# A change to a kernel

A Trainium2 kernel in raw Bass. Each change is traced through the code before it is run; then its result is given, and at the end why.

## The inputs

From the reference program:

~~~python
kernel_name = 'mk_macaron_d1_jaxref_r8_6f883d'
~~~

The reference program's inputs, by name, type and shape:

~~~text
L0_attn_x: float32 [8, 512, 128]
L0_attn_W_dq: float32 [64, 128]
L0_attn_W_uq: float32 [128, 64]
L0_attn_W_dkv: float32 [64, 128]
L0_attn_W_uk: float32 [128, 64]
L0_attn_W_uv: float32 [128, 64]
L0_attn_W_o: float32 [128, 128]
L0_ffn_wqkv: float32 [2, 128, 1536]
L0_ffn_q_scale: float32 [2, 64]
L0_ffn_k_scale: float32 [2, 64]
L0_ffn_wo: float32 [2, 512, 128]
L0_ffn_ln_g: float32 [2, 128]
L0_ffn_ln_b: float32 [2, 128]
L0_ffn_w1: float32 [2, 128, 682]
L0_ffn_b1: float32 [2, 682]
L0_ffn_w2: float32 [2, 341, 128]
L0_ffn_b2: float32 [2, 128]
~~~

## The kernel

This version passes the check below. Parts that the changes do not touch are left out, as marked.

~~~python
from contextlib import ExitStack
import numpy as np
import concourse.bass as bass
from concourse import mybir
F32 = mybir.dt.float32
F32R = mybir.dt.float32r
BF16 = mybir.dt.bfloat16
ALU = mybir.AluOpType
ACT = mybir.ActivationFunctionType
AX_X = mybir.AxisListType.X
P = 128
W = 64
# ... lines 13 to 44 left out
def macaron(nc, x, W_dq, W_uq, W_dkv, W_uk, W_uv, W_o, wqkv, q_scale, k_scale, wo, ln_g, ln_b,
# ... lines 46 to 58 left out
    with top:
# ... lines 60 to 69 left out
        BK = [PAIR[i // 2][:, i % 2, :] for i in range(8)]
        tab = sb("tab", [P, 2, 2, T])
        cst = sb("cst", [P, P + 1 + 32 + P])
        ident = cst[:, 0:P]
# ... lines 74 to 99 left out
        SQ = sb("SQ", [P, 4, 2, T])
# ... lines 101 to 107 left out
        XT = turned[:, 0:2, :]
        XTH, XTL = rounded[:, 0:4:2, :], rounded[:, 1:4:2, :]
        UM = turned[:, 6:8, :].rearrange("p b (t c) -> p b t c", c=P)
        HIGH, LOW = SQ[:, 0:2, :, :], SQ[:, 2:4, :, :]
# ... lines 112 to 126 left out
        with ExitStack() as scope:
# ... lines 128 to 149 left out
            with nc.Block() as block:
# ... lines 151 to 193 left out
                def _(act):
# ... lines 195 to 202 left out
                    for l in range(DEPTH):
                        for c in range(4):
                            nc.scalar.activation(halves(wqkv_h, l, c, True).bitcast(F32R), halves(wqkv_raw, l, c, False), ACT.Copy)
                        last = nc.scalar.activation(wqkv_h[:, l, 2 * NH * DH:].bitcast(F32R), wqkv_raw[:, l, 2 * NH * DH:], ACT.Copy)
                    last.then_inc(high, 1)
                    act.wait_ge(folded, DEPTH)
                    nc.scalar.activation(w1_h[:, :, :].bitcast(F32R), w1g[:, :, :], ACT.Copy).then_inc(high, 1)
                @block.tensor
                def _(pe):
                    pe.wait_ge(in_rows, ROWS)
                    pe.transpose(BK[7][:, 0:14], rows[:, :], ident[0:14, 0:14]).then_inc(mm, 1)
                    pe.wait_ge(in_small, SMALL)
                    pe.transpose(BK[0][0:QL, 0:P], uq[:, :], ident).then_inc(mm, 1)
                    pe.transpose(BK[1][:, 0:P], wom[:, :], ident).then_inc(mm, 1)
                    pe.wait_ge(columns, 1)
                    pe.wait_ge(in_b1, 16)
                    for c in range(3):
                        pe.transpose(BK[2][0:HCS[c], 16 * (c + 1):16 * (c + 1) + 2 * DEPTH],
                                     b1row[:, c * HC:c * HC + HCS[c]], ident[0:2 * DEPTH, 0:2 * DEPTH])
# ... lines 222 to 242 left out
                def _(dve):
# ... lines 244 to 261 left out
                    nc.vector.tensor_copy(identb[:, :], ident)
# ... lines 263 to 299 left out
        def attention_sems():
            S = {n: sem(n, "mla") for n in (
                "preset nm_zero fold_in fh_ok fl_ok xt_in xt_ok xh_ok xl_ok q_in k_in v_in qh_ok kh_ok ql_ok kl_ok rows_ok row_out vl_ok s_in nm_ok "
# ... lines 303 to 306 left out
        def put_batch(sp, S, b):
            sp.wait_ge(S["ql_ok"], b + 1)
            put_rows(sp, S, b, 0, 0, HIGH[:, 0, b % 2, :])
            put_rows(sp, S, b, 0, 1, HIGH[:, 0, b % 2, :])
            put_rows(sp, S, b, 0, 2, LOW[:, 0, b % 2, :])
            sp.wait_ge(S["kl_ok"], b + 1)
            put_rows(sp, S, b, 1, 0, HIGH[:, 1, b % 2, :])
            put_rows(sp, S, b, 1, 1, LOW[:, 1, b % 2, :])
            put_rows(sp, S, b, 1, 2, HIGH[:, 1, b % 2, :])
# ... lines 316 to 320 left out
        def ffn_phase(load, store, used, attention=False):
            with ExitStack() as scope:
# ... lines 323 to 347 left out
                A, qs_in, ks_in = attention_sems()
# ... lines 349 to 352 left out
                with nc.Block() as block:
                    @block.sync
                    def _(sp):
# ... lines 356 to 369 left out
                        def values(u):
# ... lines 371 to 398 left out
                        def attention_loads():
                            sp.wait_ge(S["ad_ok"], 4 * NU)
                            sp.dma_start(fold3.rearrange("p s e -> p (s e)"), folded_d).then_inc(A["fold_in"], 16)
                        def attention_rows():
                            sp.wait_ge(A["rows_ok"], 1)
                            for e in range(2):
                                put_rows(sp, A, e, 0, 3, LAST[:, 0, :])
                                put_rows(sp, A, e, 1, 3, LAST[:, 1, :])
                            put_batch(sp, A, 0)
# ... lines 408 to 412 left out
                        def run(task, u, *args):
                            if live(u):
                                task(u, *args)
                        for n in range(-3, NU + 4):
# ... lines 417 to 421 left out
                            run(values, n - 1)
# ... lines 423 to 429 left out
                    def _(pe):
# ... lines 431 to 435 left out
                        def tokens(u, k):
# ... lines 437 to 440 left out
                            for t in range(NT):
                                last = pe.transpose(BK[k][:, t * P:(t + 1) * P], U[:, t, :], ident)
# ... lines 443 to 455 left out
                        def values(u, t, k):
# ... lines 457 to 491 left out
                        def turn_max(u, g, k):
                            pe.wait_ge(S["mx_ok"], 2 * u + g + 1)
                            claim(k, "cb_ok", 2 * u + g + 1)
                            pe.transpose(BK[k][0:64, 0:P], MX[:, :, :], ident).then_inc(S["mt_in"], 1)
# ... lines 496 to 508 left out
                        def attend(u, j, k):
                            pe.wait_ge(S["ex_ok"], 8 * u + 4 * (j // 2) + 4)
                            pe.wait_ge(S["v1_ok"], 32 * (u + 1))
                            claim(k, "ot_ok", 4 * u + j + 1)
                            for w in range(T // W):
                                for e in range(2):
                                    h = 2 * j + e
                                    last = nc.tensor.matmul(BK[k][e * W:(e + 1) * W, w * W:(w + 1) * W],
                                                            (V1, V0)[w % 2][:, w // 2, h * DH:(h + 1) * DH],
                                                            PT[:, j // 2, h % 4, w * W:(w + 1) * W],
                                                            start=True, stop=True, skip_group_check=True)
                            last.then_inc(S["pv_in"], 1)
                        def join(u, k):
                            pe.wait_ge(S["ot_ok"], 4 * (u + 1))
                            claim(k, "z1_ok", u + 1)
                            for j in range(CH):
                                last = nc.tensor.matmul(BK[k][:, :], wo_s[:, u // NB, j, :], OT[:, j, :],
                                                        start=(j == 0), stop=(j == CH - 1))
                            last.then_inc(S["wo_in"], 1)
                        def center(u, k):
                            pe.wait_ge(S["z1_ok"], u + 1)
                            claim(k, "s2_ok", u + 1)
                            nc.tensor.matmul(BK[k][:, :], cent, Z[:, u % NB, 0:T], start=True,
                                             stop=True).then_inc(S["dt_in"], 1)
                        def variance(u, k):
                            pe.wait_ge(S["s2_ok"], u + 1)
                            claim(k, "vv_ok", u + 1)
                            for t in range(NT):
                                last = nc.tensor.matmul(BK[k][32 * t:32 * t + 32, 0:P], mean32[:, :],
                                                        SQ2[:, t * P:(t + 1) * P], start=True, stop=True,
                                                        skip_group_check=True)
                            last.then_inc(S["var_in"], 1)
                        def hidden(u, e, c, k):
                            l = u // NB
                            pe.wait_ge(S["hnl_ok"], u + 1)
                            claim(k, ("glu_ok", "ge_ok")[e], 3 * u + c + 1)
                            o = e * HID + c * HC
                            for n, (w, h) in enumerate(((w1_h, HNH), (w1_h, HNL), (w1_l, HNH))):
                                last = nc.tensor.matmul(BK[k][0:HCS[c], :], w[:, l, o:o + HCS[c]].bitcast(F32R),
                                                        h[:, :].bitcast(F32R), start=(n == 0), stop=(n == 2))
                            last.then_inc(S[("w1a_in", "w1g_in")[e]], 1)
                        def outward(u, k):
                            pe.wait_ge(S["glu_ok"], 3 * (u + 1))
                            claim(k, "z2_ok", u + 1)
                            for c in range(3):
                                last = nc.tensor.matmul(BK[k][:, :], w2_s[0:HCS[c], u // NB, c, :], GL[0:HCS[c], c, :],
                                                        start=(c == 0), stop=(c == 2))
                            last.then_inc(S["w2_in"], 1)
                        def back(u, k):
                            b = u - NB
                            if b < 0:
                                return
                            pe.wait_ge(S["z2_ok"], u + 1)
                            claim(k, "x_ok", b + 1)
                            for t in range(NT):
                                last = pe.transpose(BK[k][:, t * P:(t + 1) * P], U[:, t, :], ident)
                            last.then_inc(S["zT_in"], 1)
                        def run(task, u, *args):
                            if live(u):
                                task(u, *args)
                        def attention_tokens():
# ... lines 570 to 583 stand in the diff
                        for n in range(-3, NU + 4):
                            run(add_max, n - 2, 1)
                            run(norms, n - 1, 7)
                            run(attend, n - 2, 0, 6)
                            run(sums, n - 2, 1, 4)
                            run(back, n - 4, 7)
                            run(tokens, n, 7)
                            if attention and n == NU + 1:
# ... lines 592 to 607 stand in the diff
                            run(project, n, 1)
                            run(hidden, n - 3, 1, 2, 7)
                            run(variance, n - 2, 6)
                            run(turn_max, n - 1, 0, 7)
                            run(hidden, n - 3, 0, 0, 6)
                            run(add_max, n - 1, 0)
                            run(hidden, n - 3, 0, 1, 7)
                            run(hidden, n - 3, 0, 2, 6)
                            run(project, n, 2)
                            run(scores, n - 1, 1)
                            run(sums, n - 1, 0, 7)
                            run(project, n, 3)
                            run(turn_max, n - 1, 1, 7)
                            run(outward, n - 3, 6)
                    @block.scalar
                    def _(act):
                        chain = [0]
                        def link(ins):
                            chain[0] += 1
                            ins.then_inc(S["ach"], 1)
                            act.wait_ge(S["ach"], chain[0])
                        def high(u):
                            b = u % NB
                            if u < NB:
                                act.wait_ge(S["z0_ok"], u + 1)
                            else:
                                act.wait_ge(S["z2_ok"], u - NB + 1)
                            if u >= 1:
                                act.wait_ge(S["v_in"], 4 * u)
                                act.wait_ge(S["pr_in"], 4 * u)
                            nc.scalar.activation(HTH[:, :].bitcast(F32R), Z[:, b, 0:T], ACT.Copy).then_inc(S["hth_ok"], 1)
                        def square_a(u, m):
                            act.wait_ge(S["pr_in"], 4 * u + m + 1)
                            if u >= 1:
                                act.wait_ge(S["ss_in"], u)
                            nc.scalar.activation(SQ[:, m, 0, :], BK[4][:, :], ACT.Square).then_inc(S["sa_ok"], 1)
                        def square_b(u, m):
                            act.wait_ge(S["nb_ok"], 4 * u + m + 1)
                            if u >= 1:
                                act.wait_ge(S["ss_in"], u)
                            nc.scalar.activation(SQ[:, m, 1, :], BK[5][:, :], ACT.Square).then_inc(S["sb_ok"], 1)
                        def values(u, t, k):
                            act.wait_ge(S["v_in"], 4 * u + t + 1)
                            if u >= 1:
                                act.wait_ge(S["pv_in"], 4 * u)
                            nc.scalar.activation(V0[:, t, :], BK[k][:, :], ACT.Copy).then_inc(S["ve_ok"], 1)
                        def norms(u):
                            act.wait_ge(S["cl_ok"], u + 1)
                            if u >= 1:
                                for m in range(4):
                                    act.wait_ge(S[f"r_in{m}"], 64 * u)
                            link(nc.scalar.activation(RN[:, :], VN[:, :], ACT.Ln))
                            nc.scalar.activation(RN[:, :], RN[:, :], ACT.Exp, scale=-0.5).then_inc(S["rl_ok"], 1)
                        def softmax_exp(u, g):
                            if u >= 1:
                                act.wait_ge(S["pv_in"], 4 * (u - 1) + 2 * g + 2)
                                act.wait_ge(S["dd_in"], 2 * (u - 1) + g + 1)
                            for i in range(4):
                                act.wait_ge(S["ca_in"], 8 * u + 4 * g + i + 1)
                                nc.scalar.activation(PT[:, g, i, :], BK[i][:, :], ACT.Exp).then_inc(S["ex_ok"], 1)
                        def sums(u, g, k):
                            n = 2 * u + g
                            act.wait_ge(S["dd_in"], n + 1)
                            if n >= 1:
                                act.wait_ge(S["d_out"], 16 * n)
                            nc.scalar.activation(DR[:, :], BK[k][:, :], ACT.Ln).then_inc(S["dn_ok"], 1)
                            act.wait_ge(S["dn_ok"], n + 1)
                            nc.scalar.activation(DR[:, :], DR[:, :], ACT.Exp, scale=-1.0).then_inc(S["dl_ok"], 1)
                        def square_c(u, k):
                            act.wait_ge(S["dt_in"], u + 1)
                            if u >= 1:
                                act.wait_ge(S["hnl_ok"], u)
                                act.wait_ge(S["var_in"], u)
                            nc.scalar.activation(DC[:, :], BK[k][:, :], ACT.Copy)
                            nc.scalar.activation(SQ2[:, :], BK[k][:, :], ACT.Square).then_inc(S["s2_ok"], 1)
                        def variance(u):
                            act.wait_ge(S["vv_ok"], u + 1)
                            if u >= 1:
                                act.wait_ge(S["rv_out"], 16 * u)
                            link(nc.scalar.activation(RV[:, :], VV[:, :], ACT.Ln))
                            nc.scalar.activation(RV[:, :], RV[:, :], ACT.Exp, scale=-0.5).then_inc(S["vl_ok"], 1)
                        def high_hidden(u):
                            act.wait_ge(S["hn_ok"], u + 1)
                            if u >= 1:
                                act.wait_ge(S["w1g_in"], 3 * u)
                                act.wait_ge(S["w1a_in"], 3 * u)
                            nc.scalar.activation(HNH[:, :].bitcast(F32R), DC[:, :], ACT.Copy).then_inc(S["hnh_ok"], 1)
                        def gate(u, c, k):
                            act.wait_ge(S["w1g_in"], 3 * u + c + 1)
                            if u >= 1:
                                act.wait_ge(S["w2_in"], u)
                            nc.scalar.activation(GL[0:HCS[c], c, :], BK[k][0:HCS[c], :], ACT.Gelu,
                                                 bias=b1_s[0:HCS[c], u // NB, 1, c:c + 1]).then_inc(S["ge_ok"], 1)
                            if c == 2:
                                nc.scalar.preload_act_table_set("natural_log_exp_and_others")
                        def run(task, u, *args):
                            if live(u):
                                task(u, *args)
                        def attention_tokens():
                            act.wait_ge(A["fold_in"], 16)
                            act.wait_ge(S["ca_in"], 8 * NU)
                            nc.scalar.activation(fold_h.bitcast(F32R), fold3[:, 0:2, :], ACT.Copy).then_inc(A["fh_ok"], 1)
                            act.wait_ge(A["xt_ok"], 1)
                            act.wait_ge(S["v_in"], 4 * NU)
                            act.wait_ge(S["pr_in"], 4 * NU)
                            nc.scalar.activation(XTH[:, 0, :].bitcast(F32R), XT[:, 0, :], ACT.Copy).then_inc(A["xh_ok"], 1)
                        def attention_rows():
# ... lines 715 to 721 stand in the diff
                            run(square_b, n - 1, 3)
                            run(softmax_exp, n - 2, 1)
                            run(norms, n - 1)
                            run(sums, n - 2, 1, 4)
                            if attention and n == NU + 1:
                                attention_tokens()
                            run(gate, n - 3, 0, 5)
                            if attention and n == NU + 1:
# ... lines 730 to 738 stand in the diff
                            run(square_c, n - 2, 6)
                            run(square_a, n, 1)
                            run(gate, n - 3, 2, 7)
                            run(square_b, n, 1)
                            run(variance, n - 2)
                            run(softmax_exp, n - 1, 0)
                            run(square_a, n, 2)
                            run(square_b, n, 2)
                            run(sums, n - 1, 0, 7)
                            run(square_a, n, 3)
                    @block.vector
                    def _(dve):
                        chain = [0]
                        def link(ins):
                            chain[0] += 1
                            ins.then_inc(S["dch"], 1)
                            dve.wait_ge(S["dch"], chain[0])
                        def statistics(u):
                            if u >= NB:
                                return
                            if load:
                                dve.wait_ge(x_in[u], 16)
                            for t in range(NT):
                                norm_stats(dve, S, u * NT + t)
                        def tokens(u):
                            if u >= NB:
                                return
                            if u >= 1:
                                dve.wait_ge(S["uT_in"], u)
                            for t in range(NT):
                                norm_apply(dve, S, u * NT + t, U[:, t, :])
                        def arrive(u, k):
                            if u >= NB:
                                return
                            dve.wait_ge(S["uT_in"], u + 1)
                            nc.vector.tensor_copy(Z[0:W, u, 0:T], BK[k][0:W, :])
                            nc.vector.tensor_copy(Z[W:P, u, 1:T + 1], BK[k][W:P, :]).then_inc(S["z0_ok"], 1)
                        def rotate(u, m, z):
                            l, e = u // NB, m % 2
                            q = cols[:, 6 + 4 * e + 2 * l + z:7 + 4 * e + 2 * l + z]
                            if z == 1:
                                dve.wait_ge(S["pr_in"], 4 * u + m + 1)
                                if 4 * u + m >= 1:
                                    dve.wait_ge(S["ad_ok"], 4 * u + m)
                            else:
                                dve.wait_ge(S["sa_ok"], 4 * u + m + 1)
                            o = 2 * (1 - z)
                            nc.vector.scalar_tensor_tensor(
                                out=TP[:, o:o + 2, :], in0=BK[4 + z][:, :].unsqueeze(1).to_broadcast([P, 2, T]), scalar=q,
                                in1=tab[:, e, :, :], op0=ALU.mult, op1=ALU.mult).then_inc(S[("na_ok", "nb_ok")[z]], 1)
                        def clamp(u, k):
                            dve.wait_ge(S["ss_in"], u + 1)
                            nc.vector.tensor_scalar(VN[:, :], BK[k][:, :], 1e-24, float(2 ** RS2), ALU.max,
                                                    ALU.mult).then_inc(S["cl_ok"], 1)
                        def norms(u):
                            dve.wait_ge(S["rl_ok"], u + 1)
                            link(nc.vector.scalar_tensor_tensor(out=NT_[:, :], in0=RN[:, :], scalar=-0.5, in1=RN[:, :],
                                                                op0=ALU.mult, op1=ALU.mult))
                            link(nc.vector.tensor_tensor(NT_[:, :], NT_[:, :], VN[:, :], ALU.mult))
                            nc.vector.scalar_tensor_tensor(out=RN[:, :], in0=NT_[:, :], scalar=1.5, in1=RN[:, :],
                                                           op0=ALU.add, op1=ALU.mult).then_inc(S["nw_ok"], 1)
# ... lines 800 to 818 left out
                        def attended(u, j, k):
# ... lines 820 to 824 left out
                            dve.wait_ge(S["wo_in"], u + 1)
                            nc.vector.tensor_tensor(Z[0:W, b, 0:T], BK[k][0:W, :], Z[0:W, b, 0:T], ALU.add)
                            nc.vector.tensor_tensor(Z[W:P, b, 1:T + 1], BK[k][W:P, :], Z[W:P, b, 1:T + 1],
                                                    ALU.add).then_inc(S["z1_ok"], 1)
                        def add_eps(u, k):
                            dve.wait_ge(S["var_in"], u + 1)
                            nc.vector.tensor_scalar(VV[:, :], BK[k][:, 0:P], EPS, None, ALU.add).then_inc(S["vv_ok"], 1)
                        def variance(u):
                            dve.wait_ge(S["vl_ok"], u + 1)
                            link(nc.vector.scalar_tensor_tensor(out=VT_[:, :], in0=RV[:, :], scalar=-0.5, in1=RV[:, :],
                                                                op0=ALU.mult, op1=ALU.mult))
                            link(nc.vector.tensor_tensor(VT_[:, :], VT_[:, :], VV[:, :], ALU.mult))
                            nc.vector.scalar_tensor_tensor(out=RV[:, :], in0=VT_[:, :], scalar=1.5, in1=RV[:, :],
                                                           op0=ALU.add, op1=ALU.mult).then_inc(S["vn_ok"], 1)
                        def gated(u, c, k):
                            h_ = HCS[c]
                            dve.wait_ge(S["w1a_in"], 3 * u + c + 1)
                            dve.wait_ge(S["ge_ok"], 3 * u + c + 1)
                            nc.vector.scalar_tensor_tensor(
                                out=GL[0:h_, c, :], in0=BK[k][0:h_, :], scalar=b1_s[0:h_, u // NB, 0, c:c + 1],
                                in1=GL[0:h_, c, :], op0=ALU.add, op1=ALU.mult).then_inc(S["glu_ok"], 1)
                        def outward(u, k):
                            l, b = divmod(u, NB)
                            bias = cols[:, 4 + l:5 + l]
                            dve.wait_ge(S["w2_in"], u + 1)
                            if l == DEPTH - 1:
                                if b >= 1:
                                    dve.wait_ge(S["zT_in"], b)
                                lower, upper = U[0:W, :, :], U[W:P, :, :]
                                lower = lower.rearrange("p t c -> p (t c)")
                                upper = upper.rearrange("p t c -> p (t c)")
                            else:
                                lower, upper = Z[0:W, b, 0:T], Z[W:P, b, 1:T + 1]
                            nc.vector.scalar_tensor_tensor(out=lower, in0=BK[k][0:W, :], scalar=bias[0:W, :],
                                                           in1=Z[0:W, b, 0:T], op0=ALU.add, op1=ALU.add)
                            nc.vector.scalar_tensor_tensor(out=upper, in0=BK[k][W:P, :], scalar=bias[W:P, :],
                                                           in1=Z[W:P, b, 1:T + 1], op0=ALU.add,
                                                           op1=ALU.add).then_inc(S["z2_ok"], 1)
                        def back(u, k):
                            b = u - NB
                            if b < 0:
                                return
                            dve.wait_ge(S["zT_in"], b + 1)
                            xs = X[:, b * NT:(b + 1) * NT, :]
                            nc.vector.scalar_tensor_tensor(out=xs, in0=BK[k][:, :].rearrange("p (t c) -> p t c", t=NT),
                                                           scalar=0.5, in1=xs, op0=ALU.mult,
                                                           op1=ALU.add).then_inc(S["x_ok"], 1)
                        def run(task, u, *args):
                            if live(u):
                                task(u, *args)
                        def attention_norm(b):
                            if b == 0:
                                dve.wait_ge(S["s_in"], 2 * NU)
                            for t in range(NT):
                                norm_apply(dve, A, b * NT + t, UM[:, b, t, :])
                        def attention_statistics(b):
                            dve.wait_ge(S["x_ok"], b + 1)
                            for t in range(NT):
                                norm_stats(dve, A, b * NT + t)
                        def attention_tokens():
                            dve.wait_ge(S["ad_ok"], 4 * NU)
# ... lines 886 to 892 stand in the diff
                                                    ALU.subtract).then_inc(A["xl_ok"], 1)
# ... lines 894 to 900 stand in the diff
                            run(rotate, n, 0, 0)
                            run(maxima, n - 1, 0)
                            run(rotate, n, 1, 1)
                            run(add_eps, n - 2, 6)
                            run(spread_max, n - 1, 0, 7)
                            run(gated, n - 3, 0, 6)
                            run(rotate, n, 1, 0)
                            run(variance, n - 2)
                            run(gated, n - 3, 1, 7)
                            run(gated, n - 3, 2, 6)
                            run(rotate, n, 2, 1)
                            run(rotate, n, 2, 0)
                            run(maxima, n - 1, 1)
                            run(rotate, n, 3, 1)
                            run(spread_max, n - 1, 1, 7)
                            run(rotate, n, 3, 0)
                            run(outward, n - 3, 6)
                            run(tokens, n + 1)
                            run(clamp, n, 7)
                            run(arrive, n + 1, 7)
                            if attention and n == NU:
                                attention_statistics(0)
                                attention_norm(0)
                                attention_tokens()
                            run(attended, n - 1, 0, 6)
                            run(norms, n)
                            run(attended, n - 1, 1, 6)
# ... lines 928 to 935 stand in the diff
                            run(residual, n - 1, 7)
                            if attention and n == NU:
                                attention_statistics(1)
                            if attention and n == NU + 1:
                                attention_norm(1)
                    @block.gpsimd
                    def _(pool):
                        nc.gpsimd.memset(Z[W:P, :, 0:1], 0.0).then_inc(S["preset"], 1)
                        pool.wait_ge(S["preset"], 1)
                        nc.gpsimd.tensor_tensor(V1[W:P, 0, :].bitcast(F32R), tab[W:P, 0, 0, :], tab[W:P, 0, 0, :], ALU.subtract).then_inc(S["preset"], 1)
                        pool.wait_ge(S["preset"], 2)
                        def tokens(u):
                            if u < NB:
                                norm_rstd(pool, S, u)
                        def low(u):
                            pool.wait_ge(S["hth_ok"], u + 1)
                            nc.gpsimd.tensor_tensor(HTL[:, :].bitcast(F32R), Z[:, u % NB, 0:T], HTH[:, :],
                                                    ALU.subtract).then_inc(S["htl_ok"], 1)
                        def rotate(u, m):
                            pool.wait_ge(S["na_ok"], 4 * u + m + 1)
                            pool.wait_ge(S["nb_ok"], 4 * u + m + 1)
                            if u >= 1:
                                pool.wait_ge(S["s_in"], 2 * (u - 1) + m // 2 + 1)
                            nc.gpsimd.tensor_tensor(QK[:, m, 0, :], TP[:, 2, :], TP[:, 1, :], ALU.subtract)
                            nc.gpsimd.tensor_tensor(QK[:, m, 1, :], TP[:, 0, :], TP[:, 3, :], ALU.add).then_inc(S["ad_ok"], 1)
                        def norms(u, m):
                            pool.wait_ge(S["ad_ok"], 4 * u + m + 1)
                            pool.wait_ge(S[f"r_in{m}"], 64 * (u + 1))
                            nc.gpsimd.tensor_tensor(QK[:, m, :, :], QK[:, m, :, :],
                                                    RB[:, m, :].unsqueeze(1).to_broadcast([P, 2, T]),
                                                    ALU.mult).then_inc(S["nr_ok"], 1)
                        def hidden(u):
                            pool.wait_ge(S["s2_ok"], u + 1)
                            pool.wait_ge(S["rb_in"], 16 * (u + 1))
                            nc.gpsimd.tensor_tensor(DC[:, :], DC[:, :], RB2[:, :], ALU.mult).then_inc(S["hn_ok"], 1)
                        def attention_fold():
                            pool.wait_ge(A["fh_ok"], 1)
                            nc.gpsimd.tensor_tensor(fold_l.bitcast(F32R), fold3[:, 0:2, :], fold_h,
                                                    ALU.subtract).then_inc(A["fl_ok"], 1)
                        def low_hidden(u):
                            pool.wait_ge(S["hnh_ok"], u + 1)
                            nc.gpsimd.tensor_tensor(HNL[:, :].bitcast(F32R), DC[:, :], HNH[:, :],
                                                    ALU.subtract).then_inc(S["hnl_ok"], 1)
                        def run(task, u, *args):
                            if live(u):
                                task(u, *args)
                        for n in range(-3, NU + 4):
                            run(rotate, n - 1, 2)
                            if attention and n == NU + 1:
                                norm_rstd(pool, A, 0)
                            run(hidden, n - 3)
                            run(tokens, n)
                            run(low_hidden, n - 3)
                            if attention and n == NU + 1:
                                attention_fold()
                                norm_rstd(pool, A, 1)
                            run(rotate, n - 1, 3)
                            run(norms, n - 1, 0)
                            run(low, n)
                            run(norms, n - 1, 1)
                            run(norms, n - 1, 2)
# ... lines 997 to 1001 left out
                return list(S.values()) + x_in
        def mla_phase(used):
            with ExitStack() as scope:
# ... lines 1005 to 1047 left out
                with nc.Block() as block:
# ... lines 1049 to 1068 left out
                    def _(pe):
# ... lines 1070 to 1074 left out
                        def xt(b):
                            pe.wait_ge(S["u_ok"], NT * (b + 1))
                            claim(B_PREP, "xt_ok", b + 1)
                            for t in range(NT):
                                last = pe.transpose(BK[B_PREP][:, t * P:(t + 1) * P], UM[:, b % 2, t, :], ident)
                            last.then_inc(S["xt_in"], 1)
                        def values(b):
                            pe.wait_ge(S["xt_ok"], b + 1)
                            claim(B_PREP, "vl_ok", b + 1)
                            for t in range(NT):
                                last = nc.tensor.matmul(BK[B_PREP][:, t * P:(t + 1) * P], XT[:, b % 2, t * P:(t + 1) * P],
# ... lines 1086 to 1123 left out
                        def turn_max(G):
                            pe.wait_ge(S["nm_ok"], UN * (G + 1))
                            claim(B_PREP, "qc_ok", G + 1)
                            for i in range(NT):
                                last = pe.transpose(BK[B_PREP][:, i * P:(i + 1) * P], NM[:, G % 2, i, :], ident)
# ... lines 1129 to 1151 left out
                        def attend(G, j):
# ... lines 1153 to 1165 left out
                        def turn_out(G):
                            claim(B_O, "y_ok", G + 1)
                            for t in range(NT):
                                last = pe.transpose(BK[B_O][:, t * P:(t + 1) * P], OTL[:, t * P:(t + 1) * P], ident)
                            last.then_inc(S["y_in"], 1)
                        for m in range(STEPS):
# ... lines 1172 to 1180 left out
                            if m == FIRST_V:
                                values(0)
                            if batch_at(m, V_AT):
                                values(batch_at(m, V_AT))
# ... lines 1185 to 1188 left out
                            for j in PV_LAG:
                                g = group_at(m, PV_LAG[j])
                                if g is not None:
                                    attend(g, j)
# ... lines 1193 to 1196 left out
                    def _(act):
                        def values(b):
# ... lines 1199 to 1201 left out
                            nc.scalar.activation(VL[:, b % 2, :, :, 0:DG],
                                                 BK[B_PREP][:, :].rearrange("p (t h d) -> p t h d", t=NT, h=NG),
                                                 ACT.Copy).then_inc(S["vl_ok"], 1)
                        def high_q(b):
# ... lines 1206 to 1208 left out
                            nc.scalar.activation(HIGH[:, 0, b % 2, :].bitcast(F32R), BK[B_PREP][:, :],
                                                 ACT.Copy).then_inc(S["qh_ok"], 1)
                        def high_k(b):
                            act.wait_ge(S["k_in"], b + 1)
                            nc.scalar.activation(HIGH[:, 1, b % 2, :].bitcast(F32R), BK[B_PREP][:, :],
                                                 ACT.Copy).then_inc(S["kh_ok"], 1)
# ... lines 1215 to 1222 left out
                        def turn_out(G):
# ... lines 1224 to 1226 left out
                            nc.scalar.activation(OTL[:, :], BK[B_O][:, :], ACT.Copy).then_inc(S["ot_ok"], 1)
                        def high_x(b):
                            act.wait_ge(S["xt_ok"], b + 1)
                            if b >= 2:
                                act.wait_ge(S["k_in"], b - 1)
                            nc.scalar.activation(XTH[:, b % 2, :].bitcast(F32R), XT[:, b % 2, :],
                                                 ACT.Copy).then_inc(S["xh_ok"], 1)
                        for m in range(STEPS):
                            G, r = divmod(m, UN)
                            if m == FIRST_VL:
                                values(0)
                            if batch_at(m, VL_AT):
                                values(batch_at(m, VL_AT))
# ... lines 1240 to 1251 left out
                    def _(dve):
# ... lines 1253 to 1257 left out
                        def xt(b):
# ... lines 1259 to 1261 left out
                            nc.vector.tensor_copy(XT[:, b % 2, :], BK[B_PREP][:, :]).then_inc(S["xt_ok"], 1)
                        def low_x(b):
# ... lines 1264 to 1266 left out
                            nc.vector.tensor_tensor(XTL[:, b % 2, :].bitcast(F32R), XT[:, b % 2, :], XTH[:, b % 2, :],
                                                    ALU.subtract).then_inc(S["xl_ok"], 1)
                        def low_rows(b, s, high, low):
                            dve.wait_ge(S[high], b + 1)
                            nc.vector.tensor_tensor(LOW[:, s, b % 2, :].bitcast(F32R), BK[B_PREP][:, :],
                                                    HIGH[:, s, b % 2, :], ALU.subtract).then_inc(S[low], 1)
# ... lines 1273 to 1301 left out
                        for m in range(STEPS):
# ... lines 1303 to 1306 left out
                            for when, tiles in NORM_AT:
                                b = batch_at(m, when)
                                if b and b >= 2:
                                    dve.wait_ge(S["xt_in"], b - 1)
                                    for t in tiles:
                                        norm_apply(dve, S, b * NT + t, UM[:, b % 2, t, :])
# ... lines 1313 to 1346 left out
                return list(S.values()) + qs_in + ks_in
# ... lines 1348 to 1372 left out
~~~

## The check

Each version is built for the chip and then run in the instruction-level simulator with its race detector on. The run must end, and the outputs must be finite and agree with the reference within bounds. A version can fail by a data race, a semaphore race, a deadlock, NaN or inf, wrong values, a read of memory that it has not written, or a refusal by the build. The simulator fills memory that was never written with NaN and refuses most reads of bytes that still belong to an earlier tile.

## Change 1, to the kernel above

~~~diff
--- before.py
+++ after.py
@@ -570,14 +570,14 @@
                             pe.wait_ge(A["u_ok"], NT)
                             pe.wait_ge(S["ex_ok"], 8 * NU)
                             for t in range(NT):
-                                last = pe.transpose(BK[0][:, t * P:(t + 1) * P], UM[:, 0, t, :], ident)
+                                last = pe.transpose(BK[2][:, t * P:(t + 1) * P], UM[:, 0, t, :], ident)
                             last.then_inc(A["xt_in"], 1)
                         def attention_rows():
                             pe.wait_ge(A["xl_ok"], 1)
                             pe.wait_ge(A["fl_ok"], 1)
                             for e, ready in ((0, "q_in"), (1, "k_in")):
                                 for n, (w, h) in enumerate(((fold_h, XTH), (fold_h, XTL), (fold_l, XTH))):
-                                    last = nc.tensor.matmul(BK[1 + e][:, :], w[:, e, :].bitcast(F32R), h[:, 0, :].bitcast(F32R),
+                                    last = nc.tensor.matmul(BK[3 - e][:, :], w[:, e, :].bitcast(F32R), h[:, 0, :].bitcast(F32R),
                                                             start=(n == 0), stop=(n == 2))
                                 last.then_inc(A[ready], 1)
                         pe.wait_ge(S["preset"], PRESETS)
@@ -592,16 +592,16 @@
                                 attention_tokens()
                             run(hidden, n - 3, 1, 0, 5)
                             run(attend, n - 2, 1, 6)
-                            run(attend, n - 2, 2, 4)
+                            run(attend, n - 2, 2, 0)
+                            run(attend, n - 2, 3, 1)
                             run(values, n - 1, 0, 2)
                             run(values, n - 1, 1, 3)
-                            run(attend, n - 2, 3, 5)
-                            run(values, n - 1, 2, 7)
-                            run(values, n - 1, 3, 4)
+                            run(values, n - 1, 2, 6)
+                            run(values, n - 1, 3, 7)
+                            run(hidden, n - 3, 1, 1, 6)
                             if attention and n == NU + 1:
                                 attention_rows()
                             run(join, n - 2, 7)
-                            run(hidden, n - 3, 1, 1, 6)
                             run(project, n, 0)
                             run(scores, n - 1, 0)
                             run(center, n - 2, 6)
@@ -715,7 +715,7 @@
                             act.wait_ge(S["ss_in"], NU)
                             for e, ready, done in ((0, "q_in", "qh_ok"), (1, "k_in", "kh_ok")):
                                 act.wait_ge(A[ready], 1)
-                                nc.scalar.activation(HIGH[:, e, 0, :].bitcast(F32R), BK[1 + e][:, :], ACT.Copy).then_inc(A[done], 1)
+                                nc.scalar.activation(HIGH[:, e, 0, :].bitcast(F32R), BK[3 - e][:, :], ACT.Copy).then_inc(A[done], 1)
                         nc.scalar.preload_act_table_set("natural_log_exp_and_others")
                         for n in range(-3, NU + 4):
                             run(high_hidden, n - 3)
@@ -730,9 +730,9 @@
                                 attention_rows()
                             run(values, n - 1, 0, 2)
                             run(values, n - 1, 1, 3)
-                            run(values, n - 1, 2, 7)
+                            run(values, n - 1, 2, 6)
                             run(high, n)
-                            run(values, n - 1, 3, 4)
+                            run(values, n - 1, 3, 7)
                             run(square_a, n, 0)
                             run(gate, n - 3, 1, 6)
                             run(square_b, n, 0)
@@ -886,7 +886,7 @@
                             nc.vector.memset(LAST[:, 0, :], 0.0)
                             nc.vector.tensor_copy(LAST[:, 1, :], one_row.to_broadcast([P, T])).then_inc(A["rows_ok"], 1)
                             dve.wait_ge(A["xt_in"], 1)
-                            nc.vector.tensor_copy(XT[:, 0, :], BK[0][:, :]).then_inc(A["xt_ok"], 1)
+                            nc.vector.tensor_copy(XT[:, 0, :], BK[2][:, :]).then_inc(A["xt_ok"], 1)
                         def attention_low():
                             dve.wait_ge(A["xh_ok"], 1)
                             nc.vector.tensor_tensor(XTL[:, 0, :].bitcast(F32R), XT[:, 0, :], XTH[:, 0, :],
@@ -894,7 +894,7 @@
                         def attention_rows():
                             for e, ready, done in ((0, "qh_ok", "ql_ok"), (1, "kh_ok", "kl_ok")):
                                 dve.wait_ge(A[ready], 1)
-                                nc.vector.tensor_tensor(LOW[:, e, 0, :].bitcast(F32R), BK[1 + e][:, :], HIGH[:, e, 0, :],
+                                nc.vector.tensor_tensor(LOW[:, e, 0, :].bitcast(F32R), BK[3 - e][:, :], HIGH[:, e, 0, :],
                                                         ALU.subtract).then_inc(A[done], 1)
                         for n in range(-3, NU + 4):
                             run(rotate, n, 0, 1)
@@ -928,8 +928,8 @@
                             run(back, n - 3, 7)
                             if attention and n == NU:
                                 attention_low()
-                            run(attended, n - 1, 2, 4)
-                            run(attended, n - 1, 3, 5)
+                            run(attended, n - 1, 2, 0)
+                            run(attended, n - 1, 3, 1)
                             run(statistics, n + 2)
                             if attention and n == NU:
                                 attention_rows()
~~~

### Trace

1. Hunks in order.
 - PE `attention_tokens`: the transposes go to `BK[2]`, were `BK[0]`.
 - PE `attention_rows`: output moves to `BK[3 - e]`, so q is in bank 3 and k in bank 2 (were 1 and 2).
 - PE loop: `attend(n-2, 2)` goes from bank 4 to 0, and `attend(n-2, 3)` from 5 to 1 and ahead of `values`. `values` tile 2 goes from 7 to 6, tile 3 from 4 to 7. `hidden(n-3, 1, 1, 6)` moves ahead of `attention_rows` and `join`.
 - ACT `attention_rows`: reads `BK[3 - e]`.
 - ACT loop: `values` 2 reads bank 6, `values` 3 reads bank 7, order unchanged.
 - DVE `attention_tokens`: reads `BK[2]`. DVE `attention_rows`: reads `BK[3 - e]`. DVE `attended` 2 and 3 read banks 0 and 1.
 - No semaphore, SBUF buffer or shape changes.

2. Do writers and readers agree on banks? The transposes in `BK[2]` are read by the copy from `BK[2]`. The q and k rows are 3 and 2 on PE, ACT and DVE alike. `attend`/`attended` agree on 6, 6, 0, 1, and `values` on 2, 3, 6, 7 for PE and ACT. `hidden(...,1,1,6)` agrees with `gate(n-3, 1, 6)`. Every moved output is still a full-bank or half-bank fp32 PSUM write, the same shapes as before, so operand legality is unchanged.

3. Can `attend(u, 2)` in bank 0 overwrite live scores? `softmax_exp(u, 1)` reads `BK[0..3]` and raises `ex_ok` to 8u+8. `attend` with j = 2 waits for 8u + 4*(2//2) + 4 = 8u+8. For u = 0 that is 8, for the last u it is 8·NU. All four exponentials are finished by then. `add_max(n-2, 1)`, which precedes it on PE, is also needed for `ca_in` before those exponentials. Banks 0 and 1 are therefore drained.

4. Can the next `scores(n-1, 0)` overwrite banks 0 and 1 before DVE `attended` reads them? The body of `scores` and of `claim` is left out. A visible line settles it: `join(n-2)` stands between them on the PE queue and does `pe.wait_ge(S["ot_ok"], 4 * (u + 1))`, that is, all four `attended` of that unit. For u = 0 it waits for 4. The PE stream cannot pass this wait, so `scores` is issued only after both reads have completed. In iteration n = 1, `attend(-1)` is not live, and banks 0 and 1 have no such reader.

5. Do accumulation groups get broken in banks 0 and 1? The Trainium skill's PSUM page says a first matmul clears written bits across the bank on the quadrants written. `attend` uses `start=True, stop=True` on each piece, with no accumulation across pieces, so clearing bits does no harm to its data. The score groups of g = 1 were finished in `add_max(n-2, 1)`, and g = 0 scores start later. No open group shares the bank.

6. Bank 6: `attend` 0, `attend` 1, `values` 2, `hidden(1,1)`, then `center`. Each PE writer visible here calls `claim(k, ...)` naming its release; the call in `values` is left out, and it already used banks that others use. Release for `attend` 1 is `ot_ok` 4(n-2)+2 from `attended(n-2, 1, 6)`, which precedes every DVE wait on `join`. Release for `values` 2 is `ve_ok` 4(n-1)+3 from ACT. Before it, ACT needs `gate(n-3, 0, 5)`, whose `hidden(n-3, 1, 0, 5)` is earlier on PE, and `values` 0 and 1, which wait `pv_in` 4(n-1). That count needs `attend(n-2, 3)`, now earlier on PE. No cycle.

7. Does the earlier `hidden(n-3, 1, 1, 6)` wait on something behind it? It waits `hnl_ok` n-2, which `hidden(n-3, 1, 0, 5)` already met earlier in the iteration. Its release comes from `gate(n-3, 1, 6)`, which stands behind `square_a(n, 0)`, so it needs `project(n, 0)`. The next bank-6 user is `center(n-2, 6)`, after `project(n, 0)`. The order closes.

8. Bank 7: `values` 3 now sits there, then `join(n-2, 7)`. On ACT, `high(n)` precedes `values(n-1, 3, 7)`, so `join(n-2)` now depends on `high(n)`. Could `high(n)` need `join(n-2)`? It waits `v_in` 4n, met when PE finishes `values(n-1, 3)`, ahead of `join`; `pr_in` 4n, from `project(n-1)` in the previous iteration; and `z0_ok` n+1 or `z2_ok` n-NB+1.
 - `z0_ok`: `arrive(n, 7)` runs in DVE iteration n-1, before `attended`, and needs `tokens(n, 7)`, earlier on PE.
 - `z2_ok`: unit n-NB is finished by PE `outward` at the end of iteration n-NB+3. NB is not printed. In the passing code `project(n, 0)` consumes the output of `high(n)` in iteration n before `outward(n-3)`, so NB = 3 would already have deadlocked; NB is at least 4, and that `outward` is in an earlier iteration.
 No cycle arises. When n = NU, `high` is not live and `values` 3 runs without it.

9. Can PE `values` 3 take bank 7 in time? The earlier users are `norms(n-1, 7)`, released by `clamp`, then `tokens(n, 7)`, released by `arrive`, or for later n `back(n-4, 7)`, released by `x_ok`. The matching DVE `back` stands after `attended` 1 and before `attended` 2, whose PE input is already issued. It waits only `zT_in`, raised earlier on PE. These releases are reachable.

10. The attention tail, n = NU+1 on PE. `values(NU)`, `project` and `scores` are not live. `attention_tokens` waits `ex_ok` 8·NU, so banks 2 and 3 have no score reader left. Earlier `values` reads of banks 2 and 3 were complete: `attend(NU-1, 0)` waits `v1_ok` 32·NU; the DMA that raises it is left out, but the last scores in banks 2 and 3 came after those values anyway.

11. Is the token data in bank 2 read before k overwrites it? DVE copies `BK[2]` to `XT` with `xt_ok`; ACT waits `xt_ok` then raises `xh_ok`; DVE waits that and raises `xl_ok`; PE `attention_rows` waits `xl_ok` before either group. The chain orders the read before the bank-2 write. The q group in bank 3 comes first and accumulates three matmuls in its own bank; k has bank 2. ACT reads 3 after `q_in` while PE writes 2: different banks. DVE reads each bank after `qh_ok` or `kh_ok`, so never with ACT.

12. Does the tail deadlock? DVE in iteration NU: tokens, `attended` 0 and 1, `attention_low`, `attended` 2 and 3, rows, `residual`. PE: tokens, `hidden(1,0)`, `attend` 1 to 3, `hidden(1,1)`, rows, `join`. `hidden(1,1)` needs bank 6 from `attended` 1, which precedes `attention_low`. ACT takes `gate` 0 before its `attention_rows`, as PE issues `hidden(1,0)` before rows. `gate` 1 follows the ACT rows, but PE rows do not need it. After this, `attend` 2 and 3 hold banks 0 and 1, disjoint from 2 and 3.

13. No fault found. The riskiest new access is the pair of `attended` reads in banks 0 and 1 before the next scores, closed by `join`'s `ot_ok` wait. The riskiest new dependency is `join` behind `high(n)`, closed by its inputs being earlier. What remains unseen is the text of `claim`, `values` and `scores`. The forecast is a pass.

Verdict before the run: it passes the check (chance of passing: 90 in 100).

### Result

The version passed the check. It also gave the right result on a Trainium2 chip.

## Why change 1 passed

A near version failed with a data race:

~~~text
PsumBankConflict: PSUM bank conflict (core 0): DVE READ(banks0) and the earlier PE WRITE(banks0) both use PSUM bank 1, partitions 0-31, and nothing orders them: the earlier instruction is PE instruction #4714 and engine DVE is only synchronized with PE instructions through #4708.
Prior Instruction I-6748 :  PE Matmult out=[dt.float32@banks0_set+512:[[1024, 128], [1, 512]]] in=[dt.float32r@rounded_0_set:[[2048, 128], [1, 512]], dt.float32r@spread_0_set+256:[[512, 128], [1, 128]]] start_tensor_calc=False stop_tensor_calc=True tile_size=(128, 128) tile_position=(0, 0)  update:S[q_in_mla]++1
[cut]
~~~

From that version to this one (the hunks that bear on the fault; 2 others are left out):

~~~diff
--- before.py
+++ after.py
@@ -578,5 +578,5 @@
                             for e, ready in ((0, "q_in"), (1, "k_in")):
                                 for n, (w, h) in enumerate(((fold_h, XTH), (fold_h, XTL), (fold_l, XTH))):
-                                    last = nc.tensor.matmul(BK[1 + e][:, :], w[:, e, :].bitcast(F32R), h[:, 0, :].bitcast(F32R),
+                                    last = nc.tensor.matmul(BK[3 - e][:, :], w[:, e, :].bitcast(F32R), h[:, 0, :].bitcast(F32R),
                                                             start=(n == 0), stop=(n == 2))
                                 last.then_inc(A[ready], 1)
@@ -716,5 +716,5 @@
                             for e, ready, done in ((0, "q_in", "qh_ok"), (1, "k_in", "kh_ok")):
                                 act.wait_ge(A[ready], 1)
-                                nc.scalar.activation(HIGH[:, e, 0, :].bitcast(F32R), BK[1 + e][:, :], ACT.Copy).then_inc(A[done], 1)
+                                nc.scalar.activation(HIGH[:, e, 0, :].bitcast(F32R), BK[3 - e][:, :], ACT.Copy).then_inc(A[done], 1)
                         nc.scalar.preload_act_table_set("natural_log_exp_and_others")
                         for n in range(-3, NU + 4):
@@ -895,5 +895,5 @@
                             for e, ready, done in ((0, "qh_ok", "ql_ok"), (1, "kh_ok", "kl_ok")):
                                 dve.wait_ge(A[ready], 1)
-                                nc.vector.tensor_tensor(LOW[:, e, 0, :].bitcast(F32R), BK[1 + e][:, :], HIGH[:, e, 0, :],
+                                nc.vector.tensor_tensor(LOW[:, e, 0, :].bitcast(F32R), BK[3 - e][:, :], HIGH[:, e, 0, :],
                                                         ALU.subtract).then_inc(A[done], 1)
                         for n in range(-3, NU + 4):
~~~

The weak place is the attention tail, where banks 0 and 1 still hold `attend` 2 and 3 while PE goes on to `attention_rows`. That task's visible waits are `A["xl_ok"]` and `A["fl_ok"]`. DVE raises `xl_ok` in `attention_low()`, before `run(attended, n - 1, 2, 0)` and `run(attended, n - 1, 3, 1)`, so it says nothing of those two reads. `join`'s wait on `ot_ok` comes only after the rows.

The line that keeps this right is PE's `BK[3 - e]`: q goes to bank 3 and k to bank 2, whose score readers are done by `pe.wait_ge(S["ex_ok"], 8 * NU)`. The copy out of bank 2 precedes k through `xt_ok`, `xh_ok`, `xl_ok`.

The near version wrote q to `BK[1 + e]`, bank 1. Its message names the PE write that updates `q_in_mla` and a DVE read of bank 1. That read is `attended` 3: the `LOW` read of the same bank waits `qh_ok`, which follows `q_in`. DVE is synchronized through #4708; three `hidden` and three q matmuls would reach #4714, which fits a last `attend` matmul at #4708. The kernel before the change was protected by `attend` 3 standing in bank 5. The deciding rule, that one bank may not be used by two engines unordered in the same 32-partition quadrant, comes from the message and the PSUM page.

The trace in hindsight. The forecast was right. Step 12 decided it: "`attend` 2 and 3 hold banks 0 and 1, disjoint from 2 and 3", helped by steps 10 and 11. It lists `attention_low` before both reads but does not conclude that `xl_ok` leaves them uncovered, so step 13 names the next `scores` as the riskiest place rather than the rows.

Step 2 is false in "Every moved output is still a full-bank or half-bank": each `attend` matmul writes 64 partitions by 64 of 512 columns.

Steps 6 and 9 rested in part on the left-out `claim` and `values`, steps 3 and 5 on the left-out `add_max`, step 4 on the left-out lines of `attended` that raise `ot_ok`, step 8 on the left-out `project`, and step 10 on the left-out DMA behind `v1_ok`. Step 13 is therefore false in naming only `claim`, `values` and `scores` as unseen. The pass settles the doubts on deadlock and order in the simulator; the chip run gave the right result.

To carry over. When PSUM banks are reassigned, check each side task that writes a bank without a printed `claim`: its waits, or earlier ones on its engine's queue, must cover the last reader of the bank's new tenant in the 32-partition quadrants it writes, and a semaphore raised earlier on the reader's queue does not.
